# A change to a kernel

A Trainium2 kernel in raw Bass. Each change is traced through the code before it is run; then its result is given, and at the end why.

## The inputs

From the reference program:

~~~python
kernel_name = 'mk_macaron_d2_jaxref_r8_91cf25'
~~~

The reference program's inputs, by name, type and shape:

~~~text
L0_attn_x: float32 [2, 1024, 128]
L0_attn_Wq: float32 [128, 128]
L0_attn_bq: float32 [128]
L0_attn_Wk: float32 [128, 128]
L0_attn_bk: float32 [128]
L0_attn_Wv: float32 [128, 128]
L0_attn_bv: float32 [128]
L0_attn_Wo: float32 [128, 128]
L0_attn_bo: float32 [128]
L0_ffn_wi_w: float32 [512, 128]
L0_ffn_wo_w: float32 [128, 512]
L0_ffn_lora_As: float32 [8, 16, 128]
L0_ffn_lora_Bs: float32 [8, 512, 16]
L0_ffn_top_k_indices: int32 [2]
L0_ffn_top_k_values: float32 [2]
L1_attn_Wq: float32 [128, 128]
L1_attn_bq: float32 [128]
L1_attn_Wk: float32 [128, 128]
L1_attn_bk: float32 [128]
L1_attn_Wv: float32 [128, 128]
L1_attn_bv: float32 [128]
L1_attn_Wp: float32 [128, 128]
L1_attn_bp: float32 [128]
L1_ffn_weight: float32 [128, 128]
~~~

## The kernel

This version passes the check below. Parts that the changes do not touch are left out, as marked.

~~~python
import numpy as np
from contextlib import ExitStack, contextmanager
import concourse.bass as bass
from concourse import mybir
P = 128
BATCH, SEQ, HID = 2, 1024, 128
HEADS, HD = 16, 8
TILES = BATCH * SEQ // P
QT_TILES = SEQ // P
HB = BATCH * HEADS
FF, EXPERTS, RANK, TOPK = 512, 8, 16, 2
FC = FF // P
KEEP = int(SEQ * (1.0 - 0.9))
EPS = 1e-5
BIG = 2.0 ** 100
LOWEST = -3.0e38
CROWS = 9 * HD
ZROWS, YROWS = CROWS + 3, CROWS + 6
Z_START = 1.31
AIM1, AIM2 = 93, 91
DENSITY = 180.0
NSORT = 24
SEGS = 8
ISQ = float(1.0 / np.sqrt(np.float32(HD)))
C_ID, C_UP, C_HEAD, C_MASK = 0, 128, 256, 384
C_HSEL = C_MASK + 896
C_EXP = C_HSEL + HEADS
C_SEL0 = C_EXP + 1
C_SEL1 = C_SEL0 + 18
C_IOTA = C_SEL1 + 9
C_ROPE = C_IOTA + NSORT + 1
C_ALL = C_ROPE + 2 * SEQ
def shape_constants():
    c = np.zeros((P, C_ALL), np.float32)
    r = np.arange(P)
    c[:, C_ID:C_ID + P] = np.eye(P)
    c[:, C_UP:C_UP + P] = r[None, :] > r[:, None]
    c[:, C_HEAD:C_HEAD + P] = (r[:, None] // HD == r[None, :] // HD) / SEQ
    c[:, C_MASK:C_MASK + 896] = r[:, None] > np.arange(896)[None, :] - 384
    c[:, C_HSEL:C_HSEL + HEADS] = (r[:, None] // HD == np.arange(HEADS)[None, :]) / SEQ
    c[:, C_EXP] = r // RANK
    for d in range(HD + 1):
# ... lines 43 to 52 left out
    inv = (1.0 / np.float32(10000.0) ** (np.arange(half, dtype=np.float32) * np.float32(2.0) / np.float32(HD))).astype(np.float32)
    ang = np.arange(SEQ, dtype=np.float32)[:, None] * inv[None, :]
    freq = (r % HD) // 2
    c[:, C_ROPE:C_ROPE + SEQ] = np.cos(ang).T[freq]
    c[:, C_ROPE + SEQ:] = np.sin(ang).T[freq] * np.where(r % 2 == 0, -1.0, 1.0)[:, None]
    return c
def macaron_kernel(nc, consts, x_in, wq0, wk0, wv0, wo0, rows0, cols0, wi, wo_ff, lora_a, lora_b, idx, val,
                   wq1, wk1, wv1, wo1, rows1, cols1, wq1s, wk1s, wt, qs, ks, out):
    f32, bf, i32 = mybir.dt.float32, mybir.dt.bfloat16, mybir.dt.int32
    ALU, ACT, AX = mybir.AluOpType, mybir.ActivationFunctionType, mybir.AxisListType
    ctx = ExitStack()
    with ctx:
        def sb(name, shape, dt=f32):
            return ctx.enter_context(nc.sbuf_tensor(name, shape, dt))
        def sem(name):
            return ctx.enter_context(nc.semaphore(name))
        x = sb("x", [P, TILES, HID])
        ao = sb("ao", [P, TILES, HID])
        cst = sb("cst", [P, C_ALL])
        ident = cst[:, C_ID:C_ID + P]
# ... lines 73 to 75 left out
        maskb = sb("maskb", [P, 896], bf)
        ones = sb("ones", [P, P])
        w0 = sb("w0", [P, 3, P]); w1 = sb("w1", [P, 3, P])
        w1s = sb("w1s", [P, 2, P])
# ... lines 80 to 83 left out
        wi_sb = sb("wi_sb", [P, FF]); wo_sb = sb("wo_sb", [P, FC, P])
        idx_sb = sb("idx_sb", [P, TOPK], i32); idxf = sb("idxf", [P, TOPK]); esel = sb("esel", [P, TOPK])
        val_sb = sb("val_sb", [P, TOPK])
        wk_ff = sb("wk_ff", [P, TOPK, FF])
        wt_sb = sb("wt_sb", [P, P]); wtern = sb("wtern", [P, P]); wneg = sb("wneg", [P, P])
        wabs = sb("wabs", [P, 1]); wscale = sb("wscale", [P, 3])
        stat = sb("stat", [P, TILES, 6]); ln = sb("ln", [P, 6, TILES])
        eps = sb("eps", [P, 1])
        h = sb("h", [P, 2, 4, P]); hT = sb("hT", [P, 2, 4 * P])
        relu0 = sb("relu0", [P, 2, 4 * P]); relu1 = sb("relu1", [P, 2, 4 * P]); mix = sb("mix", [P, FC, 4 * P])
        qk_t = sb("qk_t", [P, 2, 4 * P]); res1 = sb("res1", [P, 2, 4 * P])
        rot = sb("rot", [P, 2, 4 * P])
        parts = sb("parts", [P, 2, 3, 4 * P], bf)
        qb = sb("qb", [P, TILES, HID], bf)
        qtok = sb("qtok", [P, TILES, HID], bf)
        kf = sb("kf", [P, 4, P])
        vf = sb("vf", [P, TILES, HID]); vres = sb("vres", [P, TILES, HID])
        vp = sb("vp", [P, 3, TILES, HID], bf)
        krow = sb("krow", [1, 2, P]); kcol = sb("kcol", [P, 1]); cov = sb("cov", [P, 144], bf)
        qc = sb("qc", [P, HID])
        mu = sb("mu", [P, TILES, HEADS]); sd = sb("sd", [P, TILES, HEADS]); par = sb("par", [P, 4, TILES, HEADS])
        QT = sb("QT", [P, 4, SEQ], bf); KT = sb("KT", [P, 4, SEQ], bf)
        pst = sb("pst", [P, 2, 4, QT_TILES])
        vg = sb("vg", [P, 2, QT_TILES, 32]); vu = sb("vu", [P, 2, QT_TILES, 32], bf)
        rmax = sb("rmax", [P, 2, QT_TILES]); cs = sb("cs", [P, 2, 2])
        t1 = sb("t1", [P, 2]); off2 = sb("off2", [P, 2]); cnt = sb("cnt", [P, QT_TILES])
        junk = sb("junk", [P, SEQ], bf); ind = sb("ind", [P, 2, SEQ], bf)
        cand = sb("cand", [P, QT_TILES, SEGS * 8]); cand2 = sb("cand2", [P, 2, SEGS * 8])
        srt = sb("srt", [P, QT_TILES, NSORT + 1])
        sel = sb("sel", [P, QT_TILES, NSORT + 1]); sm = sb("sm", [P, 12, QT_TILES])
        tm = sb("tm", [P, QT_TILES, 2]); tmr = sb("tmr", [P, 2, QT_TILES, 2])
        tmp = sb("tmp", [P, QT_TILES, 2, 3], bf); tmT = sb("tmT", [48, P], bf)
        em = sb("em", [P, 2, QT_TILES]); badc = sb("badc", [P, 1]); badi = sb("badi", [1, 1], i32)
        nb = sb("nb", [P, 2, 512], bf); G = sb("G", [P, 2, 512]); osb = sb("osb", [P, 512])
        fin = sb("fin", [P, 2, QT_TILES, 9]); frec = sb("frec", [P, QT_TILES])
        mark = sb("mark", [1, 2])
        fw = sb("fw", [P, SEQ]); fm = sb("fm", [P, 8])
        ps = ctx.enter_context(nc.psum_tensor("ps", [P, 8, 512], f32))
        const_in = sem("const_in")
        x_in_done = sem("x_in_done")
        out_done = sem("out_done")
        passed = sem("passed")
        dve_seq = sem("dve_seq")
        pool_seq = sem("pool_seq")
        prep_done = sem("prep_done")
        ffw_psum = sem("ffw_psum")
        ffw_done = sem("ffw_done")
        tern_psum = sem("tern_psum")
# ... lines 132 to 172 left out
        bad_ready = sem("bad_ready")
        bad_psum = sem("bad_psum")
        bad_int = sem("bad_int")
        fb_s = sem("fb_s")
        fb_read = sem("fb_read")
# ... lines 178 to 210 left out
        FB_READ_0 = 1
# ... lines 212 to 215 left out
        BAD_READY_0 = 1
        def settled(eng):
            eng.sem_inc(passed, 1)
        class Seq:
            def __init__(self, eng, counter):
                self.eng, self.s, self.n, self.k = eng, counter, 0, 0
            def link(self, ins, plain=False):
                self.n, self.k = self.n + 1, self.k + 1
                ins.then_inc(self.s, 1)
                self.eng.wait_ge(self.s, self.n)
                if plain:
                    settled(self.eng)
            @contextmanager
            def loop(self, count, per):
                start, k = self.n, self.k
                with self.eng.Fori(0, count) as i:
                    self.n = start + i * per
                    yield i
                assert self.k - k == per, (self.k - k, per)
                self.n, self.k = start + count * per, k + per * count
# ... lines 236 to 244 left out
        def cn(layer, hb, i):
            return base_n[layer] + hb * QT_TILES + i
        def cn2(layer, hb, c):
            return base_n2[layer] + hb * len(halves[layer]) + c
        def ch(layer, hb):
            return layer * HB + hb
        def over_heads(eng, layer, step):
            step(0, 0, None)
            with eng.Fori(0, (HB - 2) // 2) as i:
                step(i * 2 + 1, 1, i * 2)
                step(i * 2 + 2, 0, i * 2 + 1)
            step(HB - 1, 1, HB - 2)
            step(None, 0, HB - 1)
        def loaded(eng, layer, hb, p):
            if not (isinstance(hb, int) and hb < 0):
                eng.wait_ge((qk_loaded0, qk_loaded1)[p], 288 * (layer * HB // 2 + (hb - p) // 2 + 1))
        def bank(i):
            return ps[:, i, :]
        def SA(i):
            return ps[:, 2 * (i % 2):2 * (i % 2) + 2, :].rearrange("p a b -> p (a b)")
        ZB, LB, OB, XB = 4, 5, 6, 7
# ... lines 266 to 287 left out
                def load(hb, p):
                    slot = ch(layer, hb) % 4
                    for i in range(3):
                        for j in range(3):
                            for dst, scr, part in ((QT, qs, i), (KT, ks, j)):
                                r0 = HD * (3 * i + j)
                                sp.dma_start(dst[r0:r0 + HD, slot, :],
                                             scr[hb // HEADS, part, bass.ds((hb % HEADS) * HD, HD), :]
                                             ).then_inc((qk_loaded0, qk_loaded1)[p], 16)
                load(0, 0)
                def step(hA, p, hB):
                    if hA is None:
                        return
                    if not (isinstance(hA, int) and hA == HB - 1):
                        sp.wait_ge(l_ready, L_READY_0 + cn2(layer, hA - 2, 0))
                        loaded(sp, layer, hA - 1, 1 - p)
                        load(hA + 1, 1 - p)
                    sp.wait_ge(tm_copied, ch(layer, hA) + 1)
                    for t in range(QT_TILES):
                        sp.dma_start(QT[CROWS:YROWS, ch(layer, hA) % 4, t * P:(t + 1) * P],
                                     tmT[6 * t:6 * t + 6, :]).then_inc(tm_loaded, 16)
# ... lines 309 to 312 left out
        STAGES = [("ffn", 0, 0), ("qkv", 0, None), ("proj", 0, 1), ("ffn", 1, 2),
                  ("tern", 0, 3), ("qkv", 1, None), ("proj", 1, 4), ("tern", 1, 5)]
        LN_OF = {0: 0, 1: 1, 3: 2, 4: 3, 5: 4, 7: 5}
        X_BEFORE = {0: 0, 1: 1, 3: 2, 4: 3, 5: 4, 7: 5}
        def groups(eng, seq, per, body):
            if seq is None:
                with eng.Fori(0, 2) as b:
                    for half in range(2):
                        body(b, half)
            else:
                with seq.loop(2, per) as b:
                    for half in range(2):
                        body(b, half)
        def attention_of(s):
            return {1: 0, 5: 1}.get(s)
        @block.gpsimd
        def _(pool):
            for counter, start in (
# ... lines 331 to 333 left out
                    (s_free, S_FREE_0), (n_ready, N_READY_0), (exp_ready, EXP_READY_0), (pv_done, PV_DONE_0),
                    (fb_read, FB_READ_0), (o_copied, O_COPIED_0), (fin_psum, FIN_PSUM_0), (fin_done, FIN_DONE_0),
                    (tm_loaded, TM_LOADED_0), (bad_ready, BAD_READY_0),
            ):
                pool.sem_inc(counter, start)
            pool.wait_ge(prep_done, 1)
            for layer in range(2):
                if layer == 0:
                    pool.wait_ge(par_ready, 1)
                pool.wait_ge(v_ready, layer + 1)
                def step(hA, p, hB):
                    if hA is None:
                        return
                    b, hd = hA // HEADS, hA % HEADS
                    tl = bass.ds(b * QT_TILES, QT_TILES)
                    if layer == 0:
                        for k in range(4):
                            ins = nc.gpsimd.tensor_copy(pst[:, p, k, :].rearrange("p (t a) -> p t a", a=1),
                                                        par[:, k, tl, bass.ds(hd, 1)])
                        ins.then_inc(pst_ready, 1)
                    pool.wait_ge(pv_done, PV_DONE_0 + cn2(layer, hA - 1, 0))
                    nc.gpsimd.tensor_copy(vg[:, p, :, 0:HD], vf[:, tl, bass.ds(hd * HD, HD)]).then_inc(staged, 1)
                    if layer == 0:
                        for part in range(3):
                            nc.gpsimd.tensor_copy(vu[:, p, :, part * HD:(part + 1) * HD],
                                                  vp[:, part, tl, bass.ds(hd * HD, HD)]).then_inc(staged, 1)
                        for i in range(QT_TILES):
                            pool.wait_ge(c0_done, hA * QT_TILES + i + 1)
                            settled(pool)
                            nc.gpsimd.tensor_scalar(t1[:, i % 2:i % 2 + 1], cs[:, 0, i % 2:i % 2 + 1], pst[:, p, 1, i:i + 1],
                                                    pst[:, p, 2, i:i + 1], ALU.mult, ALU.add).then_inc(t1_ready, 1)
                            nc.gpsimd.tensor_scalar(off2[:, i % 2:i % 2 + 1], cs[:, 0, i % 2:i % 2 + 1], pst[:, p, 1, i:i + 1],
                                                    pst[:, p, 3, i:i + 1], ALU.mult, ALU.add).then_inc(pool_seq, 1)
                            pool.wait_ge(pool_seq, hA * QT_TILES + i + 1)
                            pool.wait_ge(c1_done, hA * QT_TILES + i + 1)
                            pool.wait_ge(bad_ready, BAD_READY_0 + hA)
                            settled(pool)
                            nc.gpsimd.tensor_scalar(srt[:, i, 0:1], cs[:, 1, i % 2:i % 2 + 1], pst[:, p, 1, i:i + 1],
                                                    off2[:, i % 2:i % 2 + 1], ALU.mult, ALU.add).then_inc(t2_ready, 1)
                over_heads(pool, layer, step)
        @block.scalar
        def _(act):
            def layer_norm(s):
                n = LN_OF[s]
                act.wait_ge(var_ready, n + 1)
                nc.scalar.activation(ln[:, 2, :], ln[:, 1, :], ACT.Sqrt, bias=eps[:]).then_inc(sd_ready, 1)
            def stage(s):
                kind, c, xo = STAGES[s]
                def body(b, half):
                    g = b * 2 + half
                    gg = 4 * s + g
                    act.wait_ge(hT_psum, gg + 1)
                    nc.scalar.activation(hT[:, half, :], bank(XB), ACT.Copy).then_inc(hT_ready, 1)
# ... lines 387 to 392 left out
                    if kind == "qkv":
                        kg = c * 4 + g
                        for t in range(4):
                            act.wait_ge(tok_psum, kg * 4 + t + 1)
                            tile = bass.ds(g * 4 + t, 1)
                            bk = bank(4 + t % 2)
                            if c == 0:
# ... lines 400 to 407 left out
                if kind == "qkv" and c == 0:
                    act.wait_ge(sd2_var, 1)
                    nc.scalar.activation(sd[:], sd[:], ACT.Sqrt).then_inc(sd2_ready, 1)
            def attention(layer):
                def exps(hB, cs_):
                    for c in cs_:
                        n2 = cn2(layer, hB, c)
                        act.wait_ge(l_ready, L_READY_0 + n2 + 1)
                        act.wait_ge(pv_done, PV_DONE_0 + n2 - 1)
                        nc.scalar.activation(G[:, c % 2, :], bank(LB), ACT.Exp).then_inc(exp_ready, 1)
                        if c == len0:
                            copy_o(hB, 0)
                def copy_o(hB, qb):
                    k = 2 * ch(layer, hB) + qb
                    act.wait_ge(pv_done, PV_DONE_0 + cn2(layer, hB, len(halves[layer]) if qb else len0))
                    act.wait_ge(fin_psum, FIN_PSUM_0 + k)
                    nc.scalar.activation(osb[:], bank(OB), ACT.Copy).then_inc(o_copied, 1)
                len0 = sum(1 for q, k in halves[layer] if q == 0)
                def step(hA, p, hB):
# ... lines 427 to 429 left out
                    if hB is not None and layer == 0:
                        act.wait_ge(mx_ready, hB + 1)
                        nc.scalar.activation(em[:, pB, :], sm[:, 6 + pB, :], ACT.Exp, scale=-1.0).then_inc(em_ready, 1)
                    for i in range(QT_TILES):
                        cs_ = sched[layer][i] if hB is not None else []
                        if layer == 0 and hA is not None:
                            n = hA * QT_TILES + i
                            act.wait_ge(rmax_done, n + 1)
                            nc.scalar.activation(junk[:], SA(i), ACT.Sign, bias=pst[:, p, 0, i:i + 1], scale=-1.0,
                                                 accum_out=cs[:, 0, i % 2:i % 2 + 1]).then_inc(c0_done, 1)
                        exps(hB, cs_[:1])
                        if layer == 0 and hA is not None:
                            act.wait_ge(t1_ready, n + 1)
                            act.wait_ge(c0_done, n + 1)
                            nc.scalar.activation(junk[:], SA(i), ACT.Sign, bias=t1[:, i % 2:i % 2 + 1], scale=-1.0,
                                                 accum_out=cs[:, 1, i % 2:i % 2 + 1]).then_inc(c1_done, 1)
                        exps(hB, cs_[1:])
                    if hA is not None:
                        act.wait_ge(tm_psum, ch(layer, hA) + 1)
                        act.wait_ge(tm_loaded, TM_LOADED_0 + 128 * ch(layer, hA))
                        nc.scalar.activation(tmT[:], bank(LB)[0:48, 0:64].bitcast(bf), ACT.Copy).then_inc(tm_copied, 1)
                    if hB is not None:
                        copy_o(hB, 1)
# ... lines 453 to 461 left out
        def _(pe):
            mm = nc.tensor.matmul
            def stage(s):
                kind, c, xo = STAGES[s]
                def body(b, half):
# ... lines 467 to 475 left out
                    if xo is not None:
                        yy = 4 * xo + g
                        Y = bank(4 + half)
                        pe.wait_ge(x_ready, X_READY_0 + yy - 1)
                    if kind == "ffn":
                        def down(fc):
                            pe.wait_ge(mix_ready, MIX_READY_0 + (c * 4 + g) * FC + fc + 1)
                            for t in range(4):
                                ins = mm(Y[:, t * P:(t + 1) * P], mix[:, fc, t * P:(t + 1) * P], wo_sb[:, fc, :],
                                         start=(fc == 0 and t == 0), stop=(fc == FC - 1), skip_group_check=True)
                            return ins
# ... lines 487 to 504 left out
                    if kind == "qkv":
# ... lines 506 to 513 left out
                        for t in range(4):
# ... lines 515 to 517 left out
                            mm(o, ones[0:1, :], brow[0:1, c, lo:3, :], start=True, stop=False)
                            mm(o, hT[:, half, t * P:(t + 1) * P], w[:, lo:3, :], start=False, stop=True).then_inc(tok_psum, 1)
                        if c == 0:
                            pe.wait_ge(kf_ready, 4 * (g + 1))
# ... lines 522 to 541 left out
            def attention(layer):
# ... lines 543 to 559 left out
                def final(hB, qb_):
                    k = 2 * ch(layer, hB) + qb_
                    pe.wait_ge(o_copied, O_COPIED_0 + k + 1)
                    if qb_ == 0:
                        pe.wait_ge(fin_done, FIN_DONE_0 + ch(layer, hB))
                    w = 18 if layer == 0 else 9
                    cc = C_SEL0 if layer == 0 else C_SEL1
                    for t in range(4):
                        q = qb_ * 4 + t
                        ins = mm(bank(XB)[:, q * 18:q * 18 + w], osb[:, t * P:(t + 1) * P], cst[:, cc:cc + w],
                                 start=True, stop=True)
                    ins.then_inc(fin_psum, 1)
                def half_step(hB, p, c, slot):
# ... lines 573 to 575 left out
                    if layer == 0:
# ... lines 577 to 581 left out
                        pe.wait_ge(n_ready, N_READY_0 + n2 + 1)
                        mm(bank(LB), negbig[:], nb[:, c % 2, :], start=False, stop=True).then_inc(l_ready, 1)
                    else:
                        pe.wait_ge(exp_ready, EXP_READY_0 + n2)
# ... lines 586 to 594 left out
                def push_down(hA, i):
                    pe.wait_ge(ind_ready, hA * QT_TILES + i + 1)
                    for b2 in range(2):
                        ins = mm(bank(2 * (i % 2) + b2), negbig[:], ind[:, i % 2, b2 * 512:(b2 + 1) * 512],
                                 start=False, stop=True, skip_group_check=True)
                    ins.then_inc(masked, 1)
                def step(hA, p, hB):
                    pB = 1 - p
                    if hA is not None:
                        slotA = ch(layer, hA) % 4
                        loaded(pe, layer, hA, p)
                    if hB is not None:
                        slotB = ch(layer, hB) % 4
                    for i in range(QT_TILES):
                        if hA is not None:
# ... lines 610 to 612 left out
                            pe.wait_ge(s_free, S_FREE_0 + n - 1)
                            width = SEQ if layer == 0 else (i + 1) * P
                            for b2 in range(2):
                                w = min(512, width - 512 * b2)
                                if w > 0:
                                    ins = mm(bank(2 * (i % 2) + b2)[:, 0:w], QT[0:CROWS, slotA, i * P:(i + 1) * P],
                                             KT[0:CROWS, slotA, b2 * 512:b2 * 512 + w], start=True, stop=True)
                            if layer == 1:
                                ins = mm(bank(2 * (i % 2) + i // 4)[:, (i % 4) * P:(i % 4 + 1) * P], negbig[:], upb[:],
                                         start=False, stop=True, skip_group_check=True)
                            ins.then_inc(s_ready, 1)
                        for c in (sched[layer][i] if hB is not None else []):
                            if c == 0:
                                pe.wait_ge(staged, 4 * (hB + 1) if layer == 0 else 4 * HB + hB + 1)
                                pe.wait_ge(tm_loaded, TM_LOADED_0 + 128 * (ch(layer, hB) + 1))
                            half_step(hB, pB, c, slotB)
                            if c == (10 if layer == 0 else 6):
                                final(hB, 0)
                    if hB is not None:
                        product(hB, pB, nh - 1)
                    if hA is not None:
                        if layer == 0:
                            push_down(hA, QT_TILES - 1)
                        if hB is not None:
                            pe.wait_ge(exp_ready, EXP_READY_0 + cn2(layer, hB, nh))
                        if layer == 0:
                            pe.wait_ge(bad_ready, BAD_READY_0 + hA + 1)
                            mm(bank(LB)[0:1, 0:1], badc[:], ones[:, 0:1], start=True, stop=True).then_inc(bad_psum, 1)
                            pe.wait_ge(bad_int, hA + 1)
                            settled(pe)
                            bad = pe.value_load(badi[0:1, 0:1], min_val=0, max_val=P * QT_TILES)
                            with pe.If(bad > 0):
                                with pe.Fori(0, QT_TILES) as t:
                                    pe.wait_ge(fb_read, FB_READ_0 + hA * QT_TILES + t)
                                    for b2 in range(2):
                                        ins = mm(bank(b2), QT[0:CROWS, slotA, bass.ds(t * P, P)],
                                                 KT[0:CROWS, slotA, b2 * 512:(b2 + 1) * 512], start=True, stop=True)
                                    ins.then_inc(fb_s, 1)
                            with pe.Else():
                                pe.sem_inc(fb_s, QT_TILES)
                        pe.wait_ge(tm_ready, ch(layer, hA) + 1)
                        settled(pe)
                        nc.tensor.transpose(bank(LB)[0:48, 0:64].bitcast(bf), tmp[:].rearrange("p t w r -> p (t w r)"),
                                            identb[:]).then_inc(tm_psum, 1)
                        pe.wait_ge(tm_copied, ch(layer, hA) + 1)
                    if hB is not None:
                        final(hB, 1)
                over_heads(pe, layer, step)
            pe.wait_ge(prep_done, 1)
            for k in range(TOPK):
                for fc in range(FC):
                    mm(bank(k)[:, fc * P:(fc + 1) * P], wi_sb[:, fc * P:(fc + 1) * P], ident, start=True, stop=False)
                    ins = mm(bank(k)[:, fc * P:(fc + 1) * P], la[:], lbs[:, k, fc * P:(fc + 1) * P], start=False, stop=True)
            ins.then_inc(ffw_psum, 1)
            mm(bank(2)[:, 0:1], ones[:], wabs[:], start=True, stop=True).then_inc(tern_psum, 1)
            pe.wait_ge(ffw_done, 2)
            for s in range(len(STAGES)):
# ... lines 670 to 673 left out
        def _(dve):
            V = nc.vector
            seq = Seq(dve, dve_seq)
            link = seq.link
            dve.wait_ge(const_in, 16 * 22)
            link(V.tensor_copy(identb[:], ident))
            link(V.tensor_scalar(negbig[:], ident, -BIG, None, ALU.mult))
            link(V.tensor_copy(upb[:], cst[:, C_UP:C_UP + P]))
            link(V.tensor_copy(maskb[:], cst[:, C_MASK:C_MASK + 896]))
            link(V.memset(ones[:], 1.0))
            link(V.memset(eps[:], EPS))
            link(V.memset(KT[:], 1.0))
            link(V.memset(QT[:], 0.0))
            link(V.memset(vg[:], 0.0))
            link(V.memset(vg[:, :, :, HD:HD + 1], 1.0))
# ... lines 689 to 708 left out
            LINKS = {("ffn", 0): 0, ("ffn", 1): 0, ("proj", 0): 0, ("proj", 1): 0, ("tern", 0): 0, ("tern", 1): 0,
                     ("qkv", 0): 35, ("qkv", 1): 26}
            def layer_norm(s):
# ... lines 712 to 722 left out
                link(V.tensor_scalar(ln[:, 1, :], ln[:, 1, :], 1.0 / HID, None, ALU.mult))
                V.scalar_tensor_tensor(ln[:, 1, :], ln[:, 3, :], 0.25, ln[:, 1, :], ALU.mult, ALU.add).then_inc(var_ready, 1)
                dve.wait_ge(sd_ready, n + 1)
                link(V.reciprocal(ln[:, 4, :], ln[:, 2, :]))
                link(V.scalar_tensor_tensor(ln[:, 5, :], ln[:, 0, :], -0.5, ln[:, 4, :], ALU.mult, ALU.mult))
            def stage(s):
                kind, c, xo = STAGES[s]
                def make_h(g, half):
                    gg = 4 * s + g
                    dve.wait_ge(hT_ready, HT_READY_0 + gg - 1)
                    for t in range(4):
                        tile = bass.ds(g * 4 + t, 1)
                        o = h[:, half, t, :].rearrange("p (a d) -> p a d", a=1)
                        if kind == "proj":
                            ins = V.tensor_copy(o, ao[:, tile, :])
                        else:
                            ins = V.tensor_scalar(o, x[:, tile, :], ln[:, 4, tile], ln[:, 5, tile], ALU.mult, ALU.add)
                    ins.then_inc(h_ready, 1)
                def split(w):
                    a = qk_t[:, w, :]
                    r = res1[:, w, :]
                    link(V.tensor_copy(parts[:, w, 0, :], a))
                    link(V.tensor_tensor(r, a, parts[:, w, 0, :], ALU.subtract))
                    link(V.tensor_copy(parts[:, w, 1, :], r))
                    link(V.tensor_tensor(r, r, parts[:, w, 1, :], ALU.subtract))
                    V.tensor_copy(parts[:, w, 2, :], r).then_inc(part_ready, 1)
                def body(b, half):
# ... lines 750 to 753 left out
                    if kind == "ffn":
                        for fc in range(FC):
# ... lines 756 to 762 left out
                            V.scalar_tensor_tensor(mix[:, fc, :], relu0[:, fc % 2, :], val_sb[:, 0:1], relu1[:, fc % 2, :],
                                                   ALU.mult, ALU.add).then_inc(mix_ready, 1)
                    if xo is not None:
                        dve.wait_ge(y_psum, Y_PSUM_0 + yy + 1)
                        xt = x[:, bass.ds(g * 4, 4), :]
                        V.scalar_tensor_tensor(xt, bank(4 + half).rearrange("p (a d) -> p a d", a=4),
                                               1.0 if kind == "proj" else 0.5, xt, ALU.mult, ALU.add).then_inc(x_ready, 1)
                    if kind == "qkv":
                        kg = c * 4 + g
                        dve.wait_ge(part_stored, PART_STORED_0 + 32 * kg)
                        for w in range(2):
                            dve.wait_ge(qk_psum, 2 * kg + w + 1)
                            if c == 0:
                                V.tensor_scalar(qk_t[:, w, :], bank(w), bcol[:, w:w + 1], ISQ if w == 0 else 1.0,
                                                ALU.add, ALU.mult).then_inc(qk_read, 1)
                                dve.wait_ge(qk_read, QK_READ_0 + 2 * kg + w + 1)
                            else:
                                cos = cst[:, C_ROPE + half * 512:C_ROPE + half * 512 + 512]
                                sin = cst[:, C_ROPE + SEQ + half * 512:C_ROPE + SEQ + half * 512 + 512]
                                link(V.scalar_tensor_tensor(qk_t[:, w, :], bank(w), bcol[:, 2 + w:3 + w], cos, ALU.add, ALU.mult))
                                V.scalar_tensor_tensor(rot[:, w, :], bank(2 + w), bcol[:, 4 + w:5 + w], sin, ALU.add,
                                                       ALU.mult).then_inc(qk_read, 1)
                                dve.wait_ge(qk_read, QK_READ_0 + 2 * kg + w + 1)
                                link(V.tensor_tensor(qk_t[:, w, :], qk_t[:, w, :], rot[:, w, :], ALU.add))
                                if w == 0:
                                    link(V.tensor_scalar(qk_t[:, w, :], qk_t[:, w, :], ISQ, None, ALU.mult))
                            split(w)
                            if c == 0 and w == 0:
                                V.tensor_copy(qb[:, bass.ds(g * 4, 4), :],
                                              parts[:, 0, 0, :].rearrange("p (a d) -> p a d", a=4)).then_inc(qb_ready, 1)
                        if c == 0 and half == 1:
                            dve.wait_ge(kf_used, KF_USED_0 + g + 1)
                            link(V.tensor_copy(krow[0:1, 0, :], bank(2)[0:1, 0:P]))
                            link(V.tensor_copy(kcol[:], bank(3)[:, 0:1]))
                            V.tensor_scalar(krow[0:1, 1, :], krow[0:1, 0, :], -1.0 / SEQ, None, ALU.mult).then_inc(cov_row, 1)
                            dve.wait_ge(cov_full, b + 1)
                            link(V.tensor_tensor(cov[:, 0:P], bank(6)[:, 0:P], cst[:, C_HEAD:C_HEAD + P], ALU.mult))
                            V.tensor_scalar(cov[:, P:P + HEADS], cst[:, C_HSEL:C_HSEL + HEADS], kcol[:], None,
                                            ALU.mult).then_inc(cov_ready, 1)
                            for t in range(QT_TILES):
                                j = b * QT_TILES + t
                                bk = bank(2 + t % 2)
                                tile = bass.ds(j, 1)
                                dve.wait_ge(stat_psum, j + 1)
                                link(V.tensor_tensor(qc[:].rearrange("p (a d) -> p a d", a=1),
                                                     bk[:, 0:P].rearrange("p (a d) -> p a d", a=1), qtok[:, tile, :], ALU.mult))
                                V.tensor_copy(mu[:, tile, :], bk[:, P:P + HEADS].rearrange("p (a d) -> p a d", a=1)).then_inc(stat_read, 1)
                                link(V.tensor_reduce(sd[:, tile, :].rearrange("p a d -> p (a d)"), qc[:].rearrange("p (h d) -> p h d", d=HD), AX.X, ALU.add))
                groups(dve, seq, LINKS[kind, c], body)
                if kind == "qkv":
                    dve.wait_ge(tok_read, TOK_READ_0 + 16 * (c + 1))
                    if c == 0:
                        V.tensor_scalar(sd[:], sd[:], 1e-12, None, ALU.max).then_inc(sd2_var, 1)
                        dve.wait_ge(stat_read, STAT_READ_0 + TILES)
                        dve.wait_ge(sd2_ready, 1)
                        link(V.scalar_tensor_tensor(par[:, 0], sd[:], Z_START, mu[:], ALU.mult, ALU.add))
                        link(V.tensor_scalar(par[:, 1], sd[:], -0.5 / DENSITY, None, ALU.mult))
                        link(V.scalar_tensor_tensor(par[:, 2], sd[:], (SEQ / 2 - AIM1) / DENSITY, par[:, 0], ALU.mult, ALU.add))
                        V.scalar_tensor_tensor(par[:, 3], sd[:], (SEQ / 2 - AIM2) / DENSITY, par[:, 2], ALU.mult,
                                               ALU.add).then_inc(par_ready, 1)
                        link(V.tensor_copy(vp[:, 0], vf[:]))
                        link(V.tensor_tensor(vres[:], vf[:], vp[:, 0], ALU.subtract))
                        link(V.tensor_copy(vp[:, 1], vres[:]))
                        link(V.tensor_tensor(vres[:], vres[:], vp[:, 1], ALU.subtract))
                        link(V.tensor_copy(vp[:, 2], vres[:]))
                    V.memset(mark[:], 0.0).then_inc(v_ready, 1)
            def attention(layer):
                before = seq.k
                def below(hB, c):
                    n2 = cn2(0, hB, c)
                    dve.wait_ge(z_ready, n2 + 1)
                    dve.wait_ge(pv_done, PV_DONE_0 + n2 - 1)
                    V.tensor_scalar(nb[:, c % 2, :], bank(ZB), 0.0, None, ALU.is_lt).then_inc(n_ready, 1)
                def sort(hA, i):
                    dve.wait_ge(masked, hA * QT_TILES + i + 1)
                    settled(dve)
                    for sg in range(SEGS):
                        w = SEQ // SEGS
                        ins = V.max(cand[:, i, sg * 8:sg * 8 + 8], SA(i)[:, sg * w:(sg + 1) * w])
                    ins.then_inc(s_free, 1)
                    dve.wait_ge(s_free, S_FREE_0 + hA * QT_TILES + i + 1)
                    settled(dve)
                    link(V.max(srt[:, i, 1:9], cand[:, i, :]), plain=True)
                    link(V.match_replace(cand2[:, 0, :], srt[:, i, 1:9], cand[:, i, :], LOWEST), plain=True)
                    link(V.max(srt[:, i, 9:17], cand2[:, 0, :]), plain=True)
                    link(V.match_replace(cand2[:, 1, :], srt[:, i, 9:17], cand2[:, 0, :], LOWEST), plain=True)
                    link(V.max(srt[:, i, 17:25], cand2[:, 1, :]))
                def select(hA, p):
                    iota = cst[:, C_IOTA:C_IOTA + NSORT + 1]
                    shape = [P, QT_TILES, NSORT + 1]
                    it = iota.rearrange("p (a n) -> p a n", a=1).to_broadcast(shape)
                    at, hi, lo, lm, ok, thr = (sm[:, j, :] for j in range(6))
                    link(V.tensor_scalar(at, cnt[:], -1.0, float(KEEP), ALU.mult, ALU.add))
                    for o in (hi, lo):
                        link(V.tensor_tensor(sel[:], it, at.rearrange("p (t a) -> p t a", a=1).to_broadcast(shape), ALU.is_equal))
                        link(V.tensor_tensor(sel[:], sel[:], srt[:], ALU.mult))
                        link(V.tensor_reduce(o, sel[:], AX.X, ALU.add))
                        if o is hi:
                            link(V.tensor_scalar(at, at, 1.0, None, ALU.add))
                    link(V.tensor_reduce(lm, cand[:].rearrange("p t (s e) -> p t s e", e=8)[:, :, :, 7], AX.X, ALU.max))
                    link(V.tensor_tensor(ok, lo, lm, ALU.is_ge))
                    link(V.scalar_tensor_tensor(ok, at, 1.0, ok, ALU.is_ge, ALU.mult))
                    link(V.scalar_tensor_tensor(ok, at, float(NSORT), ok, ALU.is_le, ALU.mult))
                    link(V.tensor_scalar(ok, ok, -1.0, 1.0, ALU.mult, ALU.add))
                    V.tensor_reduce(badc[:], ok, AX.X, ALU.add).then_inc(bad_ready, 1)
                    dve.wait_ge(bad_psum, hA + 1)
                    V.tensor_copy(badi[:], bank(LB)[0:1, 0:1]).then_inc(bad_int, 1)
                    dve.wait_ge(bad_int, hA + 1)
                    settled(dve)
                    bad = dve.value_load(badi[0:1, 0:1], min_val=0, max_val=P * QT_TILES)
                    rounds = KEEP // 8
                    start = seq.n
                    per = 2 + 2 * rounds + 2
                    with dve.If(bad > 0):
                        with seq.loop(QT_TILES, per) as t:
                            dve.wait_ge(fb_s, hA * QT_TILES + t + 1)
                            V.tensor_copy(fw[:], SA(0)).then_inc(fb_read, 1)
                            dve.wait_ge(fb_read, FB_READ_0 + hA * QT_TILES + t + 1)
                            link(V.memset(fm[:], 0.0), plain=True)
                            with seq.loop(rounds, 2):
                                link(V.max(fm[:], fw[:]), plain=True)
                                link(V.match_replace(fw[:], fm[:], fw[:], LOWEST), plain=True)
                            link(V.max(fm[:], fw[:]))
                            r = KEEP - 8 * rounds
                            link(V.tensor_copy(sm[:, 1, bass.ds(t, 1)], fm[:, r - 1:r]))
                            link(V.tensor_copy(sm[:, 2, bass.ds(t, 1)], fm[:, r:r + 1]))
                    with dve.Else():
                        dve.sem_inc(fb_read, QT_TILES)
                        dve.sem_inc(dve_seq, QT_TILES * per)
                    link(V.tensor_tensor(thr, hi, lo, ALU.add))
                    link(V.tensor_scalar(tm[:, :, 0], thr, -0.5, None, ALU.mult))
                    V.tensor_scalar(sm[:, 6 + p, :], rmax[:, p, :], 0.0, None, ALU.max).then_inc(mx_ready, 1)
                    dve.wait_ge(mx_ready, hA + 1)
                    link(V.scalar_tensor_tensor(tm[:, :, 1], thr, 0.5, sm[:, 6 + p, :], ALU.mult, ALU.subtract))
                def split_rows(hA):
                    link(V.tensor_copy(tmp[:, :, :, 0], tm[:]))
                    link(V.tensor_tensor(tmr[:, 0], tm[:], tmp[:, :, :, 0], ALU.subtract))
                    link(V.tensor_copy(tmp[:, :, :, 1], tmr[:, 0]))
                    link(V.tensor_tensor(tmr[:, 1], tmr[:, 0], tmp[:, :, :, 1], ALU.subtract))
                    ins = V.tensor_copy(tmp[:, :, :, 2], tmr[:, 1])
                    ins.then_inc(tm_ready, 1)
                def finish(hB, p):
# ... lines 905 to 907 left out
                    if layer == 0:
                        dve.wait_ge(em_ready, hB + 1)
                        link(V.tensor_tensor(fin[:, 0], fp[:, :, 9:18],
                                             em[:, p, :].rearrange("p (t a) -> p t a", a=1).to_broadcast([P, QT_TILES, 9]), ALU.mult))
                        ins = V.tensor_tensor(fin[:, 1], fp[:, :, 0:9], fin[:, 0], ALU.add)
                    else:
                        ins = V.tensor_copy(fin[:, 1], fp[:, :, 0:9])
                    ins.then_inc(fin_done, 1)
                    dve.wait_ge(fin_done, FIN_DONE_0 + n + 1)
                    link(V.reciprocal(frec[:], fin[:, 1, :, 8]))
                    b, hd = hB // HEADS, hB % HEADS
                    link(V.tensor_tensor(ao[:, bass.ds(b * QT_TILES, QT_TILES), bass.ds(hd * HD, HD)], fin[:, 1, :, 0:HD],
                                         frec[:].rearrange("p (t a) -> p t a", a=1).to_broadcast([P, QT_TILES, HD]), ALU.mult))
                def step(hA, p, hB):
                    for i in range(QT_TILES):
                        cs_ = sched[layer][i] if hB is not None and layer == 0 else []
                        if hA is not None:
                            n = cn(layer, hA, i)
                            dve.wait_ge(s_ready, n + 1)
                            width = SEQ if layer == 0 else (i + 1) * P
                            ins = V.tensor_reduce(rmax[:, p, i:i + 1], SA(i)[:, 0:width], AX.X, ALU.max)
                            ins.then_inc(rmax_done if layer == 0 else s_free, 1)
                        for c in cs_[:1]:
# ... lines 931 to 962 left out
def kernel(**inputs):
# ... lines 964 to 988 left out
    for name, v in host.items():
        v = np.ascontiguousarray(v)
        arrays["in_" + name] = v
        args[name] = nc.dram_tensor("in_" + name, v.shape, mybir.dt.from_np(v.dtype), kind="ExternalInput").ap()
    for name in ("qs", "ks"):
        args[name] = nc.dram_tensor(name, (BATCH, 3, HID, SEQ), mybir.dt.bfloat16, kind="Internal").ap()
    args["out"] = nc.dram_tensor("out_x", (BATCH * SEQ, HID), mybir.dt.float32, kind="ExternalOutput").ap()
# ... lines 996 to 999 left out
~~~

## The check

Each version is built for the chip and then run in the instruction-level simulator with its race detector on. The run must end, and the outputs must be finite and agree with the reference within bounds. A version can fail by a data race, a semaphore race, a deadlock, NaN or inf, wrong values, a read of memory that it has not written, or a refusal by the build. The simulator fills memory that was never written with NaN and refuses most reads of bytes that still belong to an earlier tile.

## Change 1, to the kernel above

~~~diff
--- before.py
+++ after.py
@@ -16,9 +16,9 @@
 LOWEST = -3.0e38
 CROWS = 9 * HD
 ZROWS, YROWS = CROWS + 3, CROWS + 6
-Z_START = 1.31
-AIM1, AIM2 = 93, 91
-DENSITY = 180.0
+Z_START = 1.29
+AIM1, AIM2 = 92.5, 90.5
+DENSITY1, DENSITY2 = 190.0, 225.0
 NSORT = 24
 SEGS = 8
 ISQ = float(1.0 / np.sqrt(np.float32(HD)))
@@ -101,9 +101,9 @@
         vp = sb("vp", [P, 3, TILES, HID], bf)
         krow = sb("krow", [1, 2, P]); kcol = sb("kcol", [P, 1]); cov = sb("cov", [P, 144], bf)
         qc = sb("qc", [P, HID])
-        mu = sb("mu", [P, TILES, HEADS]); sd = sb("sd", [P, TILES, HEADS]); par = sb("par", [P, 4, TILES, HEADS])
+        mu = sb("mu", [P, TILES, HEADS]); sd = sb("sd", [P, TILES, HEADS]); par = sb("par", [P, 5, TILES, HEADS])
         QT = sb("QT", [P, 4, SEQ], bf); KT = sb("KT", [P, 4, SEQ], bf)
-        pst = sb("pst", [P, 2, 4, QT_TILES])
+        pst = sb("pst", [P, 2, 5, QT_TILES])
         vg = sb("vg", [P, 2, QT_TILES, 32]); vu = sb("vu", [P, 2, QT_TILES, 32], bf)
         rmax = sb("rmax", [P, 2, QT_TILES]); cs = sb("cs", [P, 2, 2])
         t1 = sb("t1", [P, 2]); off2 = sb("off2", [P, 2]); cnt = sb("cnt", [P, QT_TILES])
@@ -113,7 +113,7 @@
         sel = sb("sel", [P, QT_TILES, NSORT + 1]); sm = sb("sm", [P, 12, QT_TILES])
         tm = sb("tm", [P, QT_TILES, 2]); tmr = sb("tmr", [P, 2, QT_TILES, 2])
         tmp = sb("tmp", [P, QT_TILES, 2, 3], bf); tmT = sb("tmT", [48, P], bf)
-        em = sb("em", [P, 2, QT_TILES]); badc = sb("badc", [P, 1]); badi = sb("badi", [1, 1], i32)
+        em = sb("em", [P, 2, QT_TILES]); badt = sb("badt", [P, QT_TILES + 1]); badi = sb("badi", [1, QT_TILES + 1], i32)
         nb = sb("nb", [P, 2, 512], bf); G = sb("G", [P, 2, 512]); osb = sb("osb", [P, 512])
         fin = sb("fin", [P, 2, QT_TILES, 9]); frec = sb("frec", [P, QT_TILES])
         mark = sb("mark", [1, 2])
@@ -347,7 +347,7 @@
                     b, hd = hA // HEADS, hA % HEADS
                     tl = bass.ds(b * QT_TILES, QT_TILES)
                     if layer == 0:
-                        for k in range(4):
+                        for k in range(5):
                             ins = nc.gpsimd.tensor_copy(pst[:, p, k, :].rearrange("p (t a) -> p t a", a=1),
                                                         par[:, k, tl, bass.ds(hd, 1)])
                         ins.then_inc(pst_ready, 1)
@@ -368,7 +368,7 @@
                             pool.wait_ge(c1_done, hA * QT_TILES + i + 1)
                             pool.wait_ge(bad_ready, BAD_READY_0 + hA)
                             settled(pool)
-                            nc.gpsimd.tensor_scalar(srt[:, i, 0:1], cs[:, 1, i % 2:i % 2 + 1], pst[:, p, 1, i:i + 1],
+                            nc.gpsimd.tensor_scalar(srt[:, i, 0:1], cs[:, 1, i % 2:i % 2 + 1], pst[:, p, 4, i:i + 1],
                                                     off2[:, i % 2:i % 2 + 1], ALU.mult, ALU.add).then_inc(t2_ready, 1)
                 over_heads(pool, layer, step)
         @block.scalar
@@ -637,17 +637,22 @@
                             pe.wait_ge(exp_ready, EXP_READY_0 + cn2(layer, hB, nh))
                         if layer == 0:
                             pe.wait_ge(bad_ready, BAD_READY_0 + hA + 1)
-                            mm(bank(LB)[0:1, 0:1], badc[:], ones[:, 0:1], start=True, stop=True).then_inc(bad_psum, 1)
+                            mm(bank(LB)[0:1, 0:QT_TILES + 1], ones[:, 0:1], badt[:], start=True, stop=True).then_inc(bad_psum, 1)
                             pe.wait_ge(bad_int, hA + 1)
                             settled(pe)
-                            bad = pe.value_load(badi[0:1, 0:1], min_val=0, max_val=P * QT_TILES)
+                            bad = pe.value_load(badi[0:1, QT_TILES:], min_val=0, max_val=P * QT_TILES)
                             with pe.If(bad > 0):
                                 with pe.Fori(0, QT_TILES) as t:
                                     pe.wait_ge(fb_read, FB_READ_0 + hA * QT_TILES + t)
-                                    for b2 in range(2):
-                                        ins = mm(bank(b2), QT[0:CROWS, slotA, bass.ds(t * P, P)],
-                                                 KT[0:CROWS, slotA, b2 * 512:(b2 + 1) * 512], start=True, stop=True)
-                                    ins.then_inc(fb_s, 1)
+                                    settled(pe)
+                                    bad_tile = pe.value_load(badi[0:1, bass.ds(t, 1)], min_val=0, max_val=P)
+                                    with pe.If(bad_tile > 0):
+                                        for b2 in range(2):
+                                            ins = mm(bank(b2), QT[0:CROWS, slotA, bass.ds(t * P, P)],
+                                                     KT[0:CROWS, slotA, b2 * 512:(b2 + 1) * 512], start=True, stop=True)
+                                        ins.then_inc(fb_s, 1)
+                                    with pe.Else():
+                                        pe.sem_inc(fb_s, 1)
                             with pe.Else():
                                 pe.sem_inc(fb_s, QT_TILES)
                         pe.wait_ge(tm_ready, ch(layer, hA) + 1)
@@ -816,9 +821,10 @@
                         dve.wait_ge(stat_read, STAT_READ_0 + TILES)
                         dve.wait_ge(sd2_ready, 1)
                         link(V.scalar_tensor_tensor(par[:, 0], sd[:], Z_START, mu[:], ALU.mult, ALU.add))
-                        link(V.tensor_scalar(par[:, 1], sd[:], -0.5 / DENSITY, None, ALU.mult))
-                        link(V.scalar_tensor_tensor(par[:, 2], sd[:], (SEQ / 2 - AIM1) / DENSITY, par[:, 0], ALU.mult, ALU.add))
-                        V.scalar_tensor_tensor(par[:, 3], sd[:], (SEQ / 2 - AIM2) / DENSITY, par[:, 2], ALU.mult,
+                        link(V.tensor_scalar(par[:, 1], sd[:], -0.5 / DENSITY1, None, ALU.mult))
+                        link(V.tensor_scalar(par[:, 4], sd[:], -0.5 / DENSITY2, None, ALU.mult))
+                        link(V.scalar_tensor_tensor(par[:, 2], sd[:], (SEQ / 2 - AIM1) / DENSITY1, par[:, 0], ALU.mult, ALU.add))
+                        V.scalar_tensor_tensor(par[:, 3], sd[:], (SEQ / 2 - AIM2) / DENSITY2, par[:, 2], ALU.mult,
                                                ALU.add).then_inc(par_ready, 1)
                         link(V.tensor_copy(vp[:, 0], vf[:]))
                         link(V.tensor_tensor(vres[:], vf[:], vp[:, 0], ALU.subtract))
@@ -863,29 +869,33 @@
                     link(V.tensor_tensor(ok, lo, lm, ALU.is_ge))
                     link(V.scalar_tensor_tensor(ok, at, 1.0, ok, ALU.is_ge, ALU.mult))
                     link(V.scalar_tensor_tensor(ok, at, float(NSORT), ok, ALU.is_le, ALU.mult))
-                    link(V.tensor_scalar(ok, ok, -1.0, 1.0, ALU.mult, ALU.add))
-                    V.tensor_reduce(badc[:], ok, AX.X, ALU.add).then_inc(bad_ready, 1)
+                    link(V.tensor_scalar(badt[:, 0:QT_TILES], ok, -1.0, 1.0, ALU.mult, ALU.add))
+                    V.tensor_reduce(badt[:, QT_TILES:], badt[:, 0:QT_TILES], AX.X, ALU.add).then_inc(bad_ready, 1)
                     dve.wait_ge(bad_psum, hA + 1)
-                    V.tensor_copy(badi[:], bank(LB)[0:1, 0:1]).then_inc(bad_int, 1)
+                    V.tensor_copy(badi[:], bank(LB)[0:1, 0:QT_TILES + 1]).then_inc(bad_int, 1)
                     dve.wait_ge(bad_int, hA + 1)
                     settled(dve)
-                    bad = dve.value_load(badi[0:1, 0:1], min_val=0, max_val=P * QT_TILES)
+                    bad = dve.value_load(badi[0:1, QT_TILES:], min_val=0, max_val=P * QT_TILES)
                     rounds = KEEP // 8
-                    start = seq.n
                     per = 2 + 2 * rounds + 2
                     with dve.If(bad > 0):
                         with seq.loop(QT_TILES, per) as t:
-                            dve.wait_ge(fb_s, hA * QT_TILES + t + 1)
-                            V.tensor_copy(fw[:], SA(0)).then_inc(fb_read, 1)
-                            dve.wait_ge(fb_read, FB_READ_0 + hA * QT_TILES + t + 1)
-                            link(V.memset(fm[:], 0.0), plain=True)
-                            with seq.loop(rounds, 2):
-                                link(V.max(fm[:], fw[:]), plain=True)
-                                link(V.match_replace(fw[:], fm[:], fw[:], LOWEST), plain=True)
-                            link(V.max(fm[:], fw[:]))
-                            r = KEEP - 8 * rounds
-                            link(V.tensor_copy(sm[:, 1, bass.ds(t, 1)], fm[:, r - 1:r]))
-                            link(V.tensor_copy(sm[:, 2, bass.ds(t, 1)], fm[:, r:r + 1]))
+                            bad_tile = dve.value_load(badi[0:1, bass.ds(t, 1)], min_val=0, max_val=P)
+                            with dve.If(bad_tile > 0):
+                                dve.wait_ge(fb_s, hA * QT_TILES + t + 1)
+                                V.tensor_copy(fw[:], SA(0)).then_inc(fb_read, 1)
+                                dve.wait_ge(fb_read, FB_READ_0 + hA * QT_TILES + t + 1)
+                                link(V.memset(fm[:], 0.0), plain=True)
+                                with seq.loop(rounds, 2):
+                                    link(V.max(fm[:], fw[:]), plain=True)
+                                    link(V.match_replace(fw[:], fm[:], fw[:], LOWEST), plain=True)
+                                link(V.max(fm[:], fw[:]))
+                                r = KEEP - 8 * rounds
+                                link(V.tensor_copy(sm[:, 1, bass.ds(t, 1)], fm[:, r - 1:r]))
+                                link(V.tensor_copy(sm[:, 2, bass.ds(t, 1)], fm[:, r:r + 1]), plain=True)
+                            with dve.Else():
+                                dve.sem_inc(fb_read, 1)
+                                dve.sem_inc(dve_seq, per)
                     with dve.Else():
                         dve.sem_inc(fb_read, QT_TILES)
                         dve.sem_inc(dve_seq, QT_TILES * per)
~~~

### Trace

1. Hunks in order.
   - Constants: `Z_START` becomes 1.29, the AIMs 92.5 and 90.5, and `DENSITY` splits into `DENSITY1` and `DENSITY2`.
   - `par` goes from 4 to 5 planes, `pst` from 4 to 5.
   - `badc` [P,1] becomes `badt` [P,9]; `badi` grows from [1,1] to [1,9].
   - Pool copies five planes and uses plane 4 in the second refinement.
   - PE's count matmul writes `bank(LB)[0:1, 0:9]`. Its fallback loop gains a per-tile load and an If/Else on `fb_s`.
   - DVE writes `par[:, 4]`.
   - DVE's `select` fills `badt`, copies nine counts, and gains a per-tile If/Else on `fb_read` and `dve_seq`. The line `start = seq.n` goes.

2. Does any old name survive? `DENSITY` is replaced at all its printed uses (par 1, 2, 3), and `badc` at its two. `start` in `select` has no printed reader; `Seq.loop` has its own `start`. No stale name shows.

3. Is the refinement arithmetic still right? `cs` accumulates sign(t − s), so cs = 1024 − 2·above.
   - First: t1 = cs·(−0.5·sd/190) + par2, with par2 = par0 + (512 − 92.5)·sd/190. This gives t0 + sd/190·(above − 92.5).
   - Second: `off2` is cs0·pst1 + pst3, and pst3 = par2 + (512 − 90.5)·sd/225, so off2 = t1 + 421.5·sd/225. Adding cs1·pst4, with pst4 = −0.5·sd/225, gives t1 + sd/225·(above1 − 90.5).
   
   The use of plane 1 in `off2` and plane 4 in `srt[:, i, 0:1]` is consistent. A poor guess only sends a tile to the fallback, since `ok` tests at ≥ 1, at ≤ 24 and lo ≥ lm.

4. Is `par[:, 4]` complete before Pool reads it? It is a `link`, which increments `dve_seq` and waits; `par_ready` comes two instructions later. Pool waits `par_ready` ≥ 1 first. Closed by `pool.wait_ge(par_ready, 1)`. The additional link stands outside `groups`, so `LINKS` 35 is not disturbed.

5. Is `pst[:, p, 4]` settled before its read? The writer and reader are both Pool, with the same partitions on each core. The Trainium skill warns of partitions another Q7 core wrote. The read also follows `c1_done`, which follows ACT's Sign reading `pst[:, p, 0]`; ACT's wait on `pst_ready`, if any, is in left-out lines. `then_inc` sits on the last copy, k = 4. Reuse of slot p is two heads later, behind Pool's waits for `pool_seq` and `c1_done` in the head between.

6. Is the count matmul legal? lhsT = `ones[:, 0:1]` is 128×1 and rhs = `badt[:]` is 128×9, so the output is 1×9 fp32, 36 bytes in one bank. Every column of `badt` is written: 0..7 by the linked `tensor_scalar`, 8 by `tensor_reduce`, whose increment of `bad_ready` PE awaits. The reduce reads columns 0..7 and writes 8, so there is no overlap. LB is guarded as before by the `exp_ready` wait when hB exists. Columns sum small integers, exact in fp32, at most 128 each and 1024 in column 8; the `max_val` bounds match.

7. Could the next head overwrite `badt` or `badi` too early? `badt` is rewritten after DVE passed `bad_psum` ≥ hA+1, so the matmul has read it. `badi` is now read later, inside PE's loop, and DVE can leave its own loop before PE does if the last tiles are good. The next write is behind `bad_psum` ≥ hA+2, incremented by a matmul that PE issues after the whole loop, whose loads fed branches already taken. Closed by `dve.wait_ge(bad_psum, hA + 1)` of the next head.

8. Do the two loops agree on values? Take hA = 0, `FB_READ_0` = 1; treat `fb_s` as starting from its own base of 0. Bad tiles: 1 and 7.
   - t=0: DVE takes Else, `fb_read` 1→2, `dve_seq` +28. PE waits `fb_read` ≥ 1, takes Else, `fb_s` = 1.
   - t=1: DVE waits `fb_s` ≥ 2. PE waits `fb_read` ≥ 2, met, runs matmuls, `fb_s` = 2. DVE copies, `fb_read` = 3, and waits ≥ 3.
   - t=2..6: DVE may run ahead to `fb_read` = 8; PE brings `fb_s` to 7.
   - t=7: DVE waits `fb_s` ≥ 8; PE waits `fb_read` ≥ 8, met, and its matmul gives 8. DVE's copy gives `fb_read` = 9.
   
   The totals are 8 each, as in the outer Else. Both sides branch on the same `badi`. No cycle.

9. Can increments of one semaphore race? On PE, a matmul's `fb_s` increment at tile t is followed by a wait for `fb_read` ≥ base+t+1, which DVE reaches only after having consumed that `fb_s`. So a later sequencer `sem_inc(fb_s, 1)` cannot overtake it. On DVE, a copy's increment is awaited by `dve.wait_ge(fb_read, ...)` before any later Else. For the last tile, PE's next `fb_s` increment lies behind `tm_ready`, after DVE's loop. Each value is reached by one definite increment.

10. Does `dve_seq` stay exact? KEEP = int(102.4) = 102, or 102 after float error too; rounds = 12, per = 2+24+2 = 28. Links in the If branch: memset 1, loop 24, max 1, copies 2, in total 28, so the assert holds. Else adds 28 by sequencer; every earlier link was waited, and the last one is now `plain=True`, putting `settled` after the wait. At t=1 after a good tile, the first link waits start+28+1, which fits.

11. Does a bank 0/1 conflict arise? PE writes `bank(0)`, `bank(1)` only in bad tiles, after `fb_read` has passed the previous bad tile's copy out of SA(0). Entry conditions at the first bad tile are those of the former t=0 or stronger.

12. Are results of good tiles kept? For those, `hi` and `lo` in `sm[:, 1]`, `sm[:, 2]` come from the sort with `ok` true on all 128 partitions; a bad tile has both overwritten for every partition with ranks 102 and 103 (fm[5], fm[6]). `thr` follows both. `ok` is no longer inverted in place, and no printed line reads it afterwards.

13. Are the new loads legal? `value_load(badi[0:1, bass.ds(t, 1)])` takes a register-held offset. The Trainium skill does not say. Its bytes are visible: PE has waited `bad_int` and again settles in the loop; DVE settled after `bad_int`. Space grows by about 1.1 KiB per partition; the full sum cannot be formed from printed lines.

14. Weighing: no fault survives. The riskiest new access is PE's late read of `badi` while DVE may run ahead; the `bad_psum` wait of the next head closes it. Remaining risk is the builder's treatment of the indexed load and nested If. The forecast is that the version will pass.

Verdict before the run: it passes the check (chance of passing: 83 in 100).

### Result

The version passed the check.

## Why change 1 passed

A near version failed with a semaphore race:

~~~text
SemaphoreRace: DVE (I-8129) waits for semaphore $154 fb_s >= 12, which can be met by PE (I-4025) (incremented it to 9), PE (I-4025) (incremented it to 10), PE (I-4025) (incremented it to 11), PE (I-4023) (incremented it to 12) and also by PE (I-4025) (incremented it to 9), PE (I-4025) (incremented it to 10), PE (I-4025) (incremented it to 11), PE (I-4025) (incremented it to 13), PE (I-4025) (incremented it to 14), PE (I-4025) (incremented it to 15), PE (I-4025) (incremented it to 16): on hardware the wait may pass after either.
~~~

From that version to this one:

~~~diff
--- before.py
+++ after.py
@@ -644,7 +644,8 @@
                             with pe.If(bad > 0):
                                 with pe.Fori(0, QT_TILES) as t:
+                                    pe.wait_ge(fb_read, FB_READ_0 + hA * QT_TILES + t)
+                                    settled(pe)
                                     bad_tile = pe.value_load(badi[0:1, bass.ds(t, 1)], min_val=0, max_val=P)
                                     with pe.If(bad_tile > 0):
-                                        pe.wait_ge(fb_read, FB_READ_0 + hA * QT_TILES + t)
                                         for b2 in range(2):
                                             ins = mm(bank(b2), QT[0:CROWS, slotA, bass.ds(t * P, P)],
~~~

The easiest place to break was `fb_s`. Inside the loop PE now raises it in two ways: the matmul's `ins.then_inc(fb_s, 1)`, and the sequencer's `pe.sem_inc(fb_s, 1)` for a good tile. `pe.wait_ge(fb_read, FB_READ_0 + hA * QT_TILES + t)` keeps them ordered because it stands before the inner If and so runs for every tile.

The near version has that wait only in the bad branch. Its message fits head 1, tile 3, where DVE's wait value is 8 + 3 + 1 = 12. I-4025 gives 9 to 11 and 13 to 16, so it is likely the Else's increment; I-4023 gives 12 and is likely the matmul's. After issuing that matmul PE could run through the remaining good tiles. Their increments could bring the count to 12 before the matmul completed, and DVE would copy unfinished scores.

With the wait outside, PE at tile 4 needs `fb_read` at `FB_READ_0` + 12 = 13. DVE reaches 13 only through the tile-3 copy, which stands behind `fb_s` ≥ 12. The rule comes from the message: a wait must not be satisfiable by different increments. The Trainium skill's PSUM page gives the mechanism: a sequencer instruction does not wait for earlier engine work to complete.

On a chip. No chip run of this version is shown, and a pass in the simulator leaves that open.

The trace in hindsight. The forecast was right. Step 9 decided it: PE's wait for tile t+1 follows every matmul increment but the last tile's, which `tm_ready` covers, and DVE meets it only after consuming that increment. Step 8's counts recount correctly: tiles 2 to 6 take `fb_read` from 3 to 8, and the last copy makes 9. Step 10's 28 links match `per`. Step 5 rested partly on left-out lines for ACT's `pst_ready` wait, and step 8 assumed a zero start for `fb_s`, which the message's 9 for head 1 fits. Step 13 left open the indexed `value_load` and the space total, and step 14 the nested If; the pass settles that the builder accepts all three.

To carry over. When a loop with one semaphore handshake per trip gains a branch that replaces engine work by a sequencer increment, check that the back-wait runs on both branches, or that a wait for the engine increment itself, or an explicit drain, stands behind it in its own branch, so that a skipped trip cannot increment before an earlier trip's engine increment has landed.
